# Stage A: the D_skip term moved onto the tensor engine as diagonal matmuls into YT, with the gate multiply moved from Pool to the vector engine

A Trainium2 kernel in raw Bass, reviewed for correctness before it was run.

## The reference

~~~python
import numpy as np
import jax
import jax.numpy as jnp
def _softmax(x, axis=-1):
    return jax.nn.softmax(x, axis=axis)
def _gelu(x):
    return jax.nn.gelu(x, approximate=True)
def _silu(x):
    return jax.nn.silu(x)
def _sigmoid(x):
    return jax.nn.sigmoid(x)
def _layernorm(x, axis=-1, eps=1e-05):
    m = jnp.mean(x, axis=axis, keepdims=True)
    v = jnp.var(x, axis=axis, keepdims=True)
    return (x - m) / jnp.sqrt(v + eps)
def _scatter_add(tgt, idx, src, axis=0):
    return tgt.at[idx].add(src)
def _segment_sum(src, seg, n):
    return jax.ops.segment_sum(src, seg, n)
kernel_name = 'mk_adaln_d1_jaxref_r4_543b01'
def setup_inputs(seed: int=0):
    np.random.seed(seed)
    _w = jnp.asarray
    def _L0_attn_setup():
        import jax, jax.numpy as jnp
        import numpy as np
        B, L, D, DIN, S, R, K = (2, 256, 256, 512, 16, 64, 4)
        key = jax.random.key(seed)
        ks = jax.random.split(key, 8)
        f = lambda k, sh, sc: jax.random.normal(k, sh, jnp.float32) * sc
        return {'x': f(ks[0], (B, L, D), 1.0), 'norm_w': jnp.ones((D,), jnp.float32), 'W_in': f(ks[1], (D, 2 * DIN), D ** (-0.5)), 'conv_w': f(ks[2], (DIN, 1, K), 0.5), 'conv_b': jnp.zeros((DIN,), jnp.float32), 'W_x': f(ks[3], (DIN, R + 2 * S), DIN ** (-0.5)), 'W_dt': f(ks[4], (R, DIN), R ** (-0.5)), 'b_dt': f(ks[5], (DIN,), 0.1), 'A_log': jnp.log(jnp.broadcast_to(jnp.arange(1, S + 1, dtype=jnp.float32), (DIN, S))), 'D_skip': jnp.ones((DIN,), jnp.float32), 'W_out': f(ks[6], (DIN, D), DIN ** (-0.5))}
    _L0_attn_in = _L0_attn_setup()
    def _L0_ffn_setup():
        import jax, jax.numpy as jnp
        import numpy as np
        E, K, D, F = (8, 2, 256, 1024)
        EPS = 1e-06
        B, S = (2, 256)
        key = jax.random.key(seed)
        ks = jax.random.split(key, 6)
        s_in = 1.0 / np.sqrt(D)
        s_mid = 1.0 / np.sqrt(F)
        return {'x': jax.random.normal(ks[0], (B, S, D), dtype=jnp.float32), 'Wg': jax.random.normal(ks[1], (D, E), dtype=jnp.float32) * s_in, 'gamma': jnp.ones((E, D), dtype=jnp.float32), 'beta': jnp.zeros((E, D), dtype=jnp.float32), 'W1': jax.random.normal(ks[2], (E, D, F), dtype=jnp.float32) * s_in, 'b1': jnp.zeros((E, F), dtype=jnp.float32), 'W2': jax.random.normal(ks[3], (E, F, D), dtype=jnp.float32) * s_mid, 'b2': jnp.zeros((E, D), dtype=jnp.float32)}
    _L0_ffn_in = _L0_ffn_setup()
    _L0_c = _w((lambda *s: np.random.randn(*s).astype(np.float32) * 0.05)(8, 256))
    _L0_wmod = _w((lambda *s: np.random.randn(*s).astype(np.float32) * 0.05)(256, 6 * 256) * 256 ** (-0.5))
    _d = {'L0_attn_x': _L0_attn_in['x'], 'L0_attn_norm_w': _L0_attn_in['norm_w'], 'L0_attn_W_in': _L0_attn_in['W_in'], 'L0_attn_conv_w': _L0_attn_in['conv_w'], 'L0_attn_conv_b': _L0_attn_in['conv_b'], 'L0_attn_W_x': _L0_attn_in['W_x'], 'L0_attn_W_dt': _L0_attn_in['W_dt'], 'L0_attn_b_dt': _L0_attn_in['b_dt'], 'L0_attn_A_log': _L0_attn_in['A_log'], 'L0_attn_D_skip': _L0_attn_in['D_skip'], 'L0_attn_W_out': _L0_attn_in['W_out'], 'L0_ffn_Wg': _L0_ffn_in['Wg'], 'L0_ffn_gamma': _L0_ffn_in['gamma'], 'L0_ffn_beta': _L0_ffn_in['beta'], 'L0_ffn_W1': _L0_ffn_in['W1'], 'L0_ffn_b1': _L0_ffn_in['b1'], 'L0_ffn_W2': _L0_ffn_in['W2'], 'L0_ffn_b2': _L0_ffn_in['b2'], 'L0_c': _L0_c, 'L0_wmod': _L0_wmod}
    _x0 = _d['L0_attn_x']
    _d['L0_attn_x'] = jax.random.normal(jax.random.fold_in(jax.random.key(seed), 1), (8, 512, 256), dtype=_x0.dtype)
    del _x0
    return _d
def reference(L0_attn_x, L0_attn_norm_w, L0_attn_W_in, L0_attn_conv_w, L0_attn_conv_b, L0_attn_W_x, L0_attn_W_dt, L0_attn_b_dt, L0_attn_A_log, L0_attn_D_skip, L0_attn_W_out, L0_ffn_Wg, L0_ffn_gamma, L0_ffn_beta, L0_ffn_W1, L0_ffn_b1, L0_ffn_W2, L0_ffn_b2, L0_c, L0_wmod):
    def _L0_attn_ref(x, norm_w, W_in, conv_w, conv_b, W_x, W_dt, b_dt, A_log, D_skip, W_out):
        import jax, jax.numpy as jnp
        import numpy as np
        B, L, D, DIN, S, R, K = (2, 256, 256, 512, 16, 64, 4)
        eps = 1e-05
        xn = x * jax.lax.rsqrt(jnp.mean(x * x, axis=-1, keepdims=True) + eps) * norm_w
        xz = xn @ W_in
        xi, z = jnp.split(xz, 2, axis=-1)
        xt = jnp.transpose(xi, (0, 2, 1))
        xc = jax.lax.conv_general_dilated(xt, conv_w, (1,), [(K - 1, 0)], feature_group_count=DIN)
        xc = jnp.transpose(xc, (0, 2, 1)) + conv_b
        xc = jax.nn.silu(xc)
        xd = xc @ W_x
        dt, Bm, Cm = jnp.split(xd, [R, R + S], axis=-1)
        dt = jax.nn.softplus(dt @ W_dt + b_dt)
        A = -jnp.exp(A_log)
        dA = jnp.exp(dt[..., None] * A)
        dBu = (dt * xc)[..., None] * Bm[:, :, None, :]
        def comb(c1, c2):
            a1, b1 = c1
            a2, b2 = c2
            return (a1 * a2, a2 * b1 + b2)
        _, h = jax.lax.associative_scan(comb, (dA, dBu), axis=1)
        y = jnp.einsum('blds,bls->bld', h, Cm) + D_skip * xc
        y = y * jax.nn.silu(z)
        return x + y @ W_out
    def _L0_ffn_ref(x, Wg, gamma, beta, W1, b1, W2, b2):
        import jax, jax.numpy as jnp
        import numpy as np
        E, K, D, F = (8, 2, 256, 1024)
        EPS = 1e-06
        B, S = (2, 256)
        orig_shape = x.shape
        xf = x.reshape(-1, orig_shape[-1])
        scores = xf @ Wg
        w, idx = jax.lax.top_k(scores, K)
        w = jax.nn.softmax(w, axis=-1)
        mu = jnp.mean(xf, axis=-1, keepdims=True)
        var = jnp.var(xf, axis=-1, keepdims=True)
        xhat = (xf - mu) * jax.lax.rsqrt(var + EPS)
        normed = xhat[None, :, :] * gamma[:, None, :] + beta[:, None, :]
        h = jax.nn.relu(jnp.einsum('end,edf->enf', normed, W1) + b1[:, None, :])
        out = jnp.einsum('enf,efd->end', h, W2) + b2[:, None, :] + xf[None, :, :]
        cw = jnp.sum(w[..., None] * jax.nn.one_hot(idx, E, dtype=w.dtype), axis=1)
        y = jnp.einsum('ne,end->nd', cw, out)
        return y.reshape(orig_shape)
    x = L0_attn_x
    mod = (_silu(L0_c) @ L0_wmod).reshape(L0_c.shape[0], 6, 1, -1)
    sa, ca, ga, sb, cb, gb = (mod[:, 0], mod[:, 1], mod[:, 2], mod[:, 3], mod[:, 4], mod[:, 5])
    ga = (2 * (ga >= 0) - 1) * jnp.maximum(jnp.abs(ga), 0.25)
    gb = (2 * (gb >= 0) - 1) * jnp.maximum(jnp.abs(gb), 0.25)
    h = _layernorm(x, axis=-1) * (1 + ca) + sa
    x = x + ga * _L0_attn_ref(h, L0_attn_norm_w, L0_attn_W_in, L0_attn_conv_w, L0_attn_conv_b, L0_attn_W_x, L0_attn_W_dt, L0_attn_b_dt, L0_attn_A_log, L0_attn_D_skip, L0_attn_W_out)
    h = _layernorm(x, axis=-1) * (1 + cb) + sb
    x = x + gb * _L0_ffn_ref(h, L0_ffn_Wg, L0_ffn_gamma, L0_ffn_beta, L0_ffn_W1, L0_ffn_b1, L0_ffn_W2, L0_ffn_b2)
    return x
_drawn_inputs = setup_inputs
def setup_inputs(seed=0):
    import zlib
    import numpy as np
    out = dict(_drawn_inputs(seed))
    spreads = {'L0_attn_norm_w': (1.0, 0.2),
     'L0_attn_conv_b': (0.0, 0.274),
     'L0_attn_D_skip': (1.0, 0.6),
     'L0_ffn_gamma': (1.0, 0.6),
     'L0_ffn_beta': (0.0, 0.664),
     'L0_ffn_b1': (0.0, 0.644),
     'L0_ffn_b2': (0.0, 0.464)}
    factors = {'L0_attn_b_dt': 4.999}
    for name, (base, spread) in spreads.items():
        noise = np.random.default_rng([zlib.crc32(name.encode()), seed]).standard_normal(out[name].shape)
        drawn = base * np.exp(spread * noise) if base else spread * noise
        out[name] = jnp.asarray(drawn.astype(out[name].dtype))
    for name, factor in factors.items():
        out[name] = (out[name] * factor).astype(out[name].dtype)
    return out
~~~

## The kernel before

This version passed the check below.

Parts that the change does not touch are left out, as marked.

~~~python
import concourse.bass as bass
from concourse import mybir
from contextlib import ExitStack
F32 = mybir.dt.float32
U32 = mybir.dt.uint32
I32 = mybir.dt.int32
ALU = mybir.AluOpType
ACT = mybir.ActivationFunctionType
AX = mybir.AxisListType
NB, L, D = 8, 512, 256
DIN, NS, R, K = 512, 16, 64, 4
E, F = 8, 1024
P = 128
NTOK = NB * L
CH = DIN // P
TI = L // P
DC = D // P
FC = F // P
XD = R + 2 * NS
NT = NTOK // P
NSLOT = 2 * NTOK // P + E
UNITS = NS * CH
PAD = K - 1
EARLY = 2
XW = D + 2 + D
YR = 4
CHUNK = 8
CHUNKS = 2 * NT // CHUNK
ONES_RING = 3
RING = 2 * CH
DA_RING = 2
LN_EPS, FFN_EPS = 1e-5, 1e-6
DT = TI // 2
P_LINKS, O_LINKS = 1, 10
def adaln_kernel(nc, x, norm_w, W_in, conv_w, conv_b, W_x, W_dt, b_dt, A_log, D_skip, W_out,
                 Wg, gamma, beta, W1, b1, W2, b2, cT, wmod, out):
    def dram(name, shape):
        return nc.dram_tensor(name, shape, F32, kind="Internal").ap()
# ... lines 39 to 44 left out
    with ctx:
        def sb(name, shape, dt=F32, stack=ctx):
            return stack.enter_context(nc.sbuf_tensor(name, shape, dt))
        def sem(name):
            return ctx.enter_context(nc.semaphore(name))
        ident = sb("ident", [P, P])
        oh = sb("oh", [P, 2, NT, E])
        wts = sb("wts", [P, NT, 2])
# ... lines 53 to 57 left out
        psum = ctx.enter_context(nc.psum_tensor("psum", [P, 8, 512], F32))
        T = psum[:, 0:2, :]
        dA = psum[:, 2:4, :]
        Q = psum[:, 4:6, :]
        MOD_PS = psum[:, 5:8, :]
        YT = psum[:, 4:8, :]
        stage_a(nc, ctx, sem, ident, oh, wts, T, dA, Q, MOD_PS, YT, mod_d, b_d, h_d, xhat_d, sum_d,
                x, norm_w, W_in, conv_w, conv_b, W_x, W_dt, b_dt, A_log, D_skip, W_out, Wg, cT, wmod)
        with ExitStack() as held:
# ... lines 67 to 74 left out
            stage_b(nc, sem, oh, row_x, row_y, pick0, pick1, tile_expert, psum,
                    w1_sb, w2_sb, b1_sb, b2_sb, gam, bet, W1, W2, b1, b2, gamma, beta, weights_in, s_we)
            stage_c(nc, sem, ident, row_x, row_y, pick0, pick1, tile_expert, psum, xhat_d, sum_d, out, w1_sb, w2_sb, b1_sb, b2_sb,
                    gam, bet, W1, W2, s_we)
def stage_a(nc, ctx, sem, ident, oh, wts, T, dA, Q, MOD_PS, YT, mod_d, b_d, h_d, xhat_d, sum_d,
            x, norm_w, W_in, conv_w, conv_b, W_x, W_dt, b_dt, A_log, D_skip, W_out, Wg, cT, wmod):
    with ExitStack() as own:
        def sb(name, shape, dt=F32):
            return own.enter_context(nc.sbuf_tensor(name, shape, dt))
        win = sb("win", [P, DC, 2 * DIN])
        wx = sb("wx", [P, CH, XD])
        wdt = sb("wdt", [R, DIN])
        wout = sb("wout", [P, CH, D])
        wg = sb("wg", [P, DC, E])
        nw = sb("nw", [P, DC])
        cw = sb("cw", [P, CH, K])
        cb = sb("cb", [P, CH])
        bdt = sb("bdt", [P, CH])
        dsk = sb("dsk", [P, CH])
        aneg = sb("aneg", [P, CH, NS])
        iota8 = sb("iota8", [P, E])
        mhalf = sb("mhalf", [P, TI])
        mone = sb("mone", [P, TI])
        xin = sb("xin", [P, TI, D])
        hmod = sb("hmod", [P, TI, D])
        xres = sb("xres", [P, TI, D])
        hres = sb("hres", [P, TI, D])
        modp = sb("modp", [P, 2, D])
        modo = sb("modo", [P, 4, D])
        xn = sb("xn", [P, TI, D])
        xnT = sb("xnT", [P, DC, L])
        xc = sb("xc", [P, 2, CH, L])
        sz = sb("sz", [P, 2, CH, L])
        xd = sb("xd", [XD, L])
        ct = sb("ct", [P, 2, TI, NS])
        dt = sb("dt", [P, 2, CH, L])
        u = sb("u", [P, 2, CH, L])
# ... lines 112 to 115 left out
        hc = sb("hc", [P, 2, DIN])
        gT = sb("gT", [P, CH, L])
        xfT = gT
        x1 = sb("x1", [P, TI, D])
        xf = sb("xf", [P, TI, D])
# ... lines 121 to 135 left out
        wmod_sb = hs[:, :, :, :].rearrange("p a c l -> p (a c l)")[:, 0:DC * 6 * D].rearrange("p (k n) -> p k n", k=DC)
        m8 = sz[0:NB, 0, :, :].rearrange("p c l -> p (c l)")[:, 0:6 * D]
        m8n = gT[0:NB, 0, 0:2 * D].rearrange("p (a d) -> p a d", a=2)
        zrow = hc[:, 0, 0:D]
        s_zero = sem("spare_rows_zeroed")
        s_w = sem("weights_loaded")
        s_ct = sem("c_loaded")
        s_id = sem("ident_steps")
        s_csilu = sem("c_silu")
        s_modps = sem("mod_ps")
# ... lines 146 to 165 left out
        s_z = sem("z_ready")
        s_zs = sem("z_silu_ready")
        s_tap = sem("conv_taps")
        s_xc = sem("xc_ready")
# ... lines 170 to 176 left out
        s_dtr = sem("dt_ps_read")
        s_dt = sem("dt_ready")
        s_u = sem("u_ready")
        s_br = [sem(f"brep_loaded{i}") for i in range(4)]
        s_dA = sem("dA_ready")
        s_dBu = sem("dBu_ready")
        s_scan = sem("scanned")
        s_tr = sem("states_transposed")
        s_y = sem("y_added")
        s_hc = sem("last_tile_times_c")
        s_acc = sem("last_tile_summed")
        s_yT = sem("yT_ps")
        s_g = sem("skip_added")
        s_gate = sem("gated")
        s_op = sem("out_ps")
        s_opr = sem("out_ps_read")
        s_x1 = sem("x1_ready")
        s_ln2r = sem("ln2_rstd")
        s_x1n = sem("x1_normalised")
        s_xfm = sem("xf_modulated")
        s_xf = sem("xf_stats")
        s_ln3r = sem("ln3_rstd")
        s_xh = sem("xhat_ready")
        s_xhst = sem("xhat_stored")
        s_xftp = sem("xfT_ps")
        s_xft = sem("xfT_ready")
        s_scp = sem("scores_ps")
# ... lines 204 to 210 left out
        BANK = (1, 0, 1, 0)
        XB, OB = 0, 1
# ... lines 213 to 215 left out
        def immediate(eng):
            eng.wait_ge(s_id, 2)
        def sequences(eng, prologue, body, epilogue):
            prologue()
            body(0, 0, False, True, True)
            with eng.Fori(0, (NB - 4) // 2) as turn:
                body(2 * turn + 1, 1, True, True, True)
                body(2 * turn + 2, 0, True, True, True)
            body(NB - 3, 1, True, True, True)
            body(NB - 2, 0, True, True, False)
            body(NB - 1, 1, True, False, False)
            epilogue()
        block = own.enter_context(nc.Block())
        @block.sync
        def _(sp):
# ... lines 231 to 233 left out
            for dst, src in ((win[:, :, :], W_in.rearrange("(k p) n -> p k n", p=P)),
# ... lines 235 to 237 left out
                             (nw[:, :], norm_w), (cw[:, :, :], conv_w), (cb[:, :], conv_b),
                             (bdt[:, :], b_dt), (dsk[:, :], D_skip), (aneg[:, :, :], A_log)):
                sp.dma_start(dst, src).then_inc(s_w, 16)
            sp.wait_ge(s_modr, 1)
# ... lines 242 to 313 left out
            sequences(sp, prologue, body, epilogue)
        @block.gpsimd
        def _(pool):
            pool.memset(zrow, 0.0)
# ... lines 318 to 320 left out
            pool.memset(eps[:, 1, :], FFN_EPS)
            pool.iota(iota8[:, :], [[1, E]], base=0, channel_multiplier=0, allow_small_or_imprecise_dtypes=True).then_inc(s_const, 1)
            pool.memset(ident[:, :], 0.0).then_inc(s_id, 1)
            pool.wait_ge(s_id, 1)
            pool.affine_select(out=ident[:, :], in_=ident[:, :], compare_op=ALU.not_equal, fill=1.0, base=0,
                               pattern=[[-1, P]], channel_multiplier=1).then_inc(s_id, 1)
            pl, ol = sem("pool_links_p"), sem("pool_links_o")
            def rstd_on(s, count, which, src, add, ready):
                nc.gpsimd.tensor_tensor(tmp[:, which, :], src, add, ALU.add).then_inc(s, 1)
                pool.wait_ge(s, count)
                return nc.gpsimd.tensor_tensor(rs[:, which, :], tmp[:, which, :], mhalf[:, :], ALU.pow).then_inc(ready, 1)
            def shift_on(s, count, which, ready):
                nc.gpsimd.tensor_tensor(nb[:, which, :], mv[:, which, :, 0], mone[:, :], ALU.mult).then_inc(s, 1)
                pool.wait_ge(s, count)
                nc.gpsimd.tensor_tensor(nb[:, which, :], nb[:, which, :], rs[:, which, :], ALU.mult).then_inc(ready, 1)
            def ln1(n):
                pool.wait_ge(s_ln1, n + 1)
                rstd_on(pl, 5 * n + 1, 0, mv[:, 0, :, 1], eps[:, 0, :], pl)
                shift_on(pl, 5 * n + 3, 0, s_ln1r)
            def p_mod(n):
                h = hmod[:, :, :]
                pool.wait_ge(s_hn, n + 1)
                nc.gpsimd.tensor_tensor(h, h, modp[:, 1, :].unsqueeze(1).to_broadcast([P, TI, D]), ALU.mult).then_inc(pl, 1)
                pool.wait_ge(pl, 5 * n + 4)
                nc.gpsimd.tensor_tensor(h, h, modp[:, 0, :].unsqueeze(1).to_broadcast([P, TI, D]), ALU.add).then_inc(s_h, 1)
            def rms(n):
                pool.wait_ge(s_sq, n + 1)
                rstd_on(pl, 5 * n + 5, 3, ssq[:, :], eps[:, 0, :], s_rms)
            def gate(n, p):
                pool.wait_ge(s_zs, n + 1)
                for c in range(CH):
                    pool.wait_ge(s_g, n * CH + c + 1)
                    nc.gpsimd.tensor_tensor(gT[:, c, :], gT[:, c, :], sz[:, p, c, :], ALU.mult).then_inc(s_gate, 1)
            def ln2(n):
                pool.wait_ge(s_x1, n + 1)
                rstd_on(ol, 7 * n + 1, 1, mv[:, 1, :, 1], eps[:, 0, :], ol)
                shift_on(ol, 7 * n + 3, 1, s_ln2r)
            def o_mod(n):
                pool.wait_ge(s_x1n, n + 1)
                nc.gpsimd.tensor_tensor(xf[:, :, :], xf[:, :, :], modo[:, 2, :].unsqueeze(1).to_broadcast([P, TI, D]), ALU.mult).then_inc(ol, 1)
                pool.wait_ge(ol, 7 * n + 4)
                nc.gpsimd.tensor_tensor(xf[:, :, :], xf[:, :, :], modo[:, 1, :].unsqueeze(1).to_broadcast([P, TI, D]), ALU.add).then_inc(s_xfm, 1)
            def ln3(n):
                pool.wait_ge(s_xf, n + 1)
                rstd_on(ol, 7 * n + 5, 2, mv[:, 2, :, 1], eps[:, 1, :], ol)
                shift_on(ol, 7 * n + 7, 2, s_ln3r)
            def base(n):
                pool.wait_ge(s_scaled, n + 1)
                nc.gpsimd.tensor_tensor(x1[:, :, :], x1[:, :, :], xf[:, :, :], ALU.add).then_inc(s_base, 1)
            def inputs(n, p, s):
                pool.wait_ge(s_br[s % 4], 16 * (n * (NS // 4) + s // 4 + 1))
                if s == 0:
                    pool.wait_ge(s_u, n + 1)
                for c in range(CH):
                    i = s * CH + c
                    after(pool, s_scan, n * UNITS + i - RING + 1)
                    nc.gpsimd.tensor_tensor(dBu[:, i % RING, :], u[:, p, c, :], brep[:, s % 4, :], ALU.mult).then_inc(s_dBu, 1)
            def prologue():
                for n in range(2):
                    ln1(n)
                    p_mod(n)
                    rms(n)
            def body(n, p, has_o, has_p, has_r):
                for s in range(NS):
                    inputs(n, p, s)
                    if has_o and s == 3:
                        gate(n - 1, 1 - p)
                    if has_r and s == 4:
                        ln1(n + 2)
                    if has_r and s == 6:
                        p_mod(n + 2)
                    if has_o and s == 7:
                        ln2(n - 1)
                    if has_o and s == 9:
                        o_mod(n - 1)
                    if has_o and s == 10:
                        ln3(n - 1)
                    if has_r and s == 11:
                        rms(n + 2)
# ... lines 400 to 408 left out
        def _(act):
# ... lines 410 to 450 left out
            def z_in(n, p, c):
                act.wait_ge(s_zp, n * CH + c + 1)
                nc.scalar.activation(sz[:, p, c, :], Q[:, BANK[c], :], ACT.Copy).then_inc(s_z, 1)
            def silu_x(n, p):
                act.wait_ge(s_tap, (n + 1) * CH * PAD)
                nc.scalar.activation(xc[:, p, :, :], xc[:, p, :, :], ACT.Silu).then_inc(s_xc, 1)
            def silu_z(n, p):
                act.wait_ge(s_z, n * CH + CH)
                nc.scalar.activation(sz[:, p, :, :], sz[:, p, :, :], ACT.Silu).then_inc(s_zs, 1)
            def exps_again():
                nc.scalar.preload_act_table_set("natural_log_exp_and_others")
            def xd_copy(n):
# ... lines 463 to 465 left out
                act.wait_ge(s_xd, n + 1)
                act.dma_start(b_d[bass.ds(n, 1), :, :].rearrange("a s l -> (a s) l"), xd[R:R + NS, :]).then_inc(s_bst, 16)
            def c_copy(n, p):
                act.wait_ge(s_cp, n + 1)
# ... lines 470 to 587 left out
            def epilogue():
                for k in range(2):
                    times_c(NB - 1, 1, NS - 1, k)
                o_norm(NB - 1)
                scores_in(NB - 1)
                o_xhat(NB - 1)
                top_exp(NB - 1)
            sequences(act, prologue, body, epilogue)
        @block.tensor
        def _(pe):
            pe.wait_ge(s_csilu, 1)
            for j in range(3):
                for k in range(DC):
                    last = nc.tensor.matmul(MOD_PS[0:NB, j, :], cts[:, k, :], wmod_sb[:, k, j * 512:(j + 1) * 512],
                                            start=(k == 0), stop=(k == DC - 1))
                last.then_inc(s_modps, 1)
            pe.wait_ge(s_id, 2)
            pe.wait_ge(s_w, 16 * 11)
            pe.wait_ge(s_m8, 3)
            def norm_t(n):
                pe.wait_ge(s_xn, n + 1)
                for c in range(DC):
                    for i in range(TI):
                        last = nc.tensor.transpose(Q[:, c, i * P:(i + 1) * P], xn[:, i, c * P:(c + 1) * P], ident[:, :])
                last.then_inc(s_xntp, 1)
            def in_proj_x(n, c, bank, taps):
                if c == 0:
                    pe.wait_ge(s_xnt, n + 1)
                after(pe, s_tap, taps)
                for k in range(DC):
                    last = nc.tensor.matmul(Q[:, bank, :], win[:, k, c * P:(c + 1) * P], xnT[:, k, :],
                                            start=(k == 0), stop=(k == DC - 1))
                last.then_inc(s_xip, 1)
            def in_proj_z(n, c):
# ... lines 622 to 625 left out
                for k in range(DC):
                    last = nc.tensor.matmul(Q[:, BANK[c], :], win[:, k, DIN + c * P:DIN + (c + 1) * P], xnT[:, k, :],
                                            start=(k == 0), stop=(k == DC - 1))
                last.then_inc(s_zp, 1)
            def x_proj(n, p):
                pe.wait_ge(s_xc, n + 1)
                for c in range(CH):
                    last = nc.tensor.matmul(Q[0:XD, XB, :], wx[:, c, :], xc[:, p, c, :],
                                            start=(c == 0), stop=(c == CH - 1))
                last.then_inc(s_xdp, 1)
            def c_t(n):
                pe.wait_ge(s_xd, n + 1)
                for i in range(TI):
                    last = nc.tensor.transpose(Q[:, XB, i * XD:(i + 1) * XD], xd[:, i * P:(i + 1) * P], ident[0:XD, 0:XD])
                last.then_inc(s_cp, 1)
            def dt_proj(n, c):
                if c == 1:
                    pe.wait_ge(s_c, n + 1)
                if c >= 2:
                    pe.wait_ge(s_dtr, n * CH + c - 1)
                nc.tensor.matmul(Q[:, BANK[c], :], wdt[:, c * P:(c + 1) * P], xd[0:R, :],
                                 start=True, stop=True).then_inc(s_dtp, 1)
            def states(n, s, i):
                if i == 0:
                    pe.wait_ge(s_scan, n * UNITS + CH * (s + 1))
                if i < DT:
                    after(pe, s_y, DT * (n * NS + s) + i)
                else:
                    after(pe, s_hc, 2 * (n * NS + s) + i - DT)
                for c in range(CH):
                    last = nc.tensor.transpose(T[:, i // DT, c * P:(c + 1) * P], hs[:, s % 2, c, i * P:(i + 1) * P], ident[:, :])
                last.then_inc(s_tr, 1)
            def add_up(n, s, k):
                pe.wait_ge(s_hc, 2 * (n * NS + s) + k + 1)
                if s == 0 and k == 0:
                    after(pe, s_g, n * CH)
                for c in range(CH):
                    last = nc.tensor.matmul(YT[:, DT + k, c * P:(c + 1) * P], hc[:, k, c * P:(c + 1) * P], ident[:, :],
                                            start=(s == 0 and c == 0), stop=(s == NS - 1), is_transpose=True,
                                            skip_group_check=True)
                last.then_inc(s_acc, 1)
            def y_t(n):
                pe.wait_ge(s_y, DT * NS * (n + 1))
                for i in range(DT):
                    for c in range(CH):
                        last = nc.tensor.transpose(YT[:, i, c * P:(c + 1) * P], y[:, i, c * P:(c + 1) * P], ident[:, :])
                last.then_inc(s_yT, 1)
            def out_proj(n, projected, i):
                if i == 0:
                    pe.wait_ge(s_gate, (n + 1) * CH)
                    after(pe, s_xnt, projected)
                    pe.wait_ge(s_oload, 48 * (n + 1))
                if i == 2:
                    pe.wait_ge(s_opr, 2 * n + 1)
                at = slice((i % 2) * D, (i % 2 + 1) * D)
                nc.tensor.matmul(Q[:, OB, at], ident[:, :], hres[:, i, :], start=True, stop=False)
                for c in range(CH):
                    last = nc.tensor.matmul(Q[:, OB, at], gT[:, c, i * P:(i + 1) * P], wout[:, c, :], start=False, stop=(c == CH - 1))
                last.then_inc(s_op, 1)
            def xf_t(n):
                pe.wait_ge(s_xfm, n + 1)
                for c in range(DC):
                    for i in range(TI):
                        last = nc.tensor.transpose(Q[:, c, i * P:(i + 1) * P], xf[:, i, c * P:(c + 1) * P], ident[:, :])
                last.then_inc(s_xftp, 1)
            def scores(n):
                pe.wait_ge(s_xft, n + 1)
                for i in range(TI):
                    for c in range(DC):
                        last = nc.tensor.matmul(Q[:, XB, i * E:(i + 1) * E], xfT[:, c, i * P:(i + 1) * P], wg[:, c, :],
                                                start=(c == 0), stop=(c == DC - 1))
                last.then_inc(s_scp, 1)
# ... lines 698 to 702 left out
                c_t(0)
                for c in range(CH):
                    dt_proj(0, c)
                for c in range(CH):
                    in_proj_z(0, c)
            def body(n, p, has_o, has_p, has_r):
                if has_o:
                    pe.wait_ge(s_z, (n + 1) * CH)
                    y_t(n - 1)
                for s in range(NS):
                    states(n, s, 0)
                    states(n, s, 2)
                    if has_p and s == 1:
                        if has_o:
                            pe.wait_ge(s_g, n * CH)
                        else:
                            pe.wait_ge(s_z, CH)
                        norm_t(n + 1)
                    if has_p and s in (2, 3, 4, 5):
                        in_proj_x(n + 1, s - 2, XB, (n + 1) * CH * PAD + PAD * (s - 2))
                    if has_p and s == 7:
                        x_proj(n + 1, 1 - p)
                    if has_p and s == 8:
                        c_t(n + 1)
                    if has_o and s == 9:
                        after(pe, s_c, n + 2 if has_p else n + 1)
                        xf_t(n - 1)
# ... lines 730 to 745 left out
                    if has_p and s == 9:
                        dt_proj(n + 1, 0)
                    if has_p and s == 10:
                        dt_proj(n + 1, 2)
                    if has_p and s == 12:
                        in_proj_z(n + 1, 1)
                    if has_p and s == 13:
                        in_proj_z(n + 1, 3)
                    add_up(n, s, 1)
            def epilogue():
                pe.wait_ge(s_scr, NB - 1)
                y_t(NB - 1)
                for i in range(TI):
                    out_proj(NB - 1, NB, i)
                xf_t(NB - 1)
                scores(NB - 1)
            sequences(pe, prologue, body, epilogue)
        @block.vector
        def _(dve):
            own_p, own_o = sem("dve_links_p"), sem("dve_links_o")
            count = {"p": 0, "o": 0}
            def link(ins, kind, n):
                s, per = (own_p, P_LINKS) if kind == "p" else (own_o, O_LINKS)
                ins.then_inc(s, 1)
                count[kind] += 1
# ... lines 771 to 782 left out
            for m in (1, 4):
                then(nc.vector.tensor_scalar(m6[:, m, :], m6[:, m, :], 1.0, None, ALU.add))
            for m in (2, 5):
                a, b = m8n[:, 0, :], m8n[:, 1, :]
                then(nc.vector.tensor_scalar(a, m6[:, m, :], -1.0, None, ALU.mult))
                then(nc.vector.tensor_tensor(a, a, m6[:, m, :], ALU.max))
                then(nc.vector.tensor_scalar(b, m6[:, m, :], 0.0, 2.0, ALU.is_ge, ALU.mult))
                then(nc.vector.tensor_scalar(b, b, -1.0, None, ALU.add))
                then(nc.vector.tensor_scalar(a, a, 0.25, None, ALU.max))
                then(nc.vector.tensor_tensor(m6[:, m, :], a, b, ALU.mult))
            nc.vector.tensor_copy(tif[0:1, 0, 0:1], m6[0:1, 0, 0:1]).then_inc(s_modr, 1)
            dve.wait_ge(s_const, 1)
            dve.wait_ge(s_w, 16 * 11)
            dve.wait_ge(s_modst, 16)
            def carrier():
                nc.vector.memset(spare[:, :], 0.0)
            def stats(kind, n, src, which, ready):
                for i in range(TI):
                    last = nc.vector.bn_stats(bs[:, which, i, :], src[:, i, :])
                link(last, kind, n)
                carrier()
                for i in range(TI):
                    last = nc.vector.bn_aggr(mv[:, which, i, :], bs[:, which, i, :])
                last.then_inc(ready, 1)
            def p_stats(n):
                dve.wait_ge(s_pload, 32 * (n + 1))
                after(dve, s_ln1r, n)
                stats("p", n, xin, 0, s_ln1)
            def conv(n, p, c, bank):
                dve.wait_ge(s_xi, n * CH + c + 1)
                for k in range(PAD):
                    late = PAD - k
                    if k > 0:
                        dve.wait_ge(s_tap, (n * CH + c) * PAD + k)
                    nc.vector.scalar_tensor_tensor(xc[:, p, c, late:], Q[:, bank, 0:L - late], cw[:, c, k:k + 1], xc[:, p, c, late:],
                                                   ALU.mult, ALU.add).then_inc(s_tap, 1)
            def dt_sum(n, p):
                dve.wait_ge(s_sp, n + 1)
                nc.vector.tensor_tensor(dt[:, p, :, :], dt[:, p, :, :], u[:, p, :, :], ALU.add).then_inc(s_dt, 1)
            def dt_x(n, p):
                dve.wait_ge(s_dt, n + 1)
                nc.vector.tensor_tensor(u[:, p, :, :], dt[:, p, :, :], xc[:, p, :, :], ALU.mult).then_inc(s_u, 1)
            def scan(n, s, c):
                i = s * CH + c
                if c == 0 and s >= 2:
                    dve.wait_ge(s_tr, n * UNITS + TI * (s - 1))
                elif c == 0:
                    after(dve, s_tr, (n - 1) * UNITS + TI * (NS - 1 + s))
                dve.wait_ge(s_dA, n * UNITS + i + 1)
                dve.wait_ge(s_dBu, n * UNITS + i + 1)
                nc.vector.tensor_tensor_scan(hs[:, s % 2, c, :], dA[:, i % DA_RING, :], dBu[:, i % RING, :], 0.0,
                                             ALU.mult, ALU.add).then_inc(s_scan, 1)
            def add_y(n, p, s, i):
                dve.wait_ge(s_tr, n * UNITS + TI * s + 2 * i + 1)
                c_s = ct[:, p, i, s:s + 1]
                if s == 0:
                    after(dve, s_yT, n)
                    ins = nc.vector.tensor_scalar(y[:, i, :], T[:, 0, :], c_s, None, ALU.mult)
                else:
                    dve.wait_ge(s_y, DT * (n * NS + s - 1) + i + 1)
                    ins = nc.vector.scalar_tensor_tensor(y[:, i, :], T[:, 0, :], c_s, y[:, i, :], ALU.mult, ALU.add)
                ins.then_inc(s_y, 1)
            def o_skip(n, p):
                dve.wait_ge(s_yT, n + 1)
                dve.wait_ge(s_acc, 2 * NS * (n + 1))
                for c in range(CH):
                    def by_tile(v):
                        return v.rearrange("p (i t) -> p i t", i=TI)
                    nc.vector.scalar_tensor_tensor(by_tile(gT[:, c, :]), by_tile(xc[:, p, c, :]), dsk[:, c:c + 1],
                                                   YT[:, :, c * P:(c + 1) * P], ALU.mult, ALU.add).then_inc(s_g, 1)
            def o_resid_half(n, half):
                dve.wait_ge(s_op, TI * n + 2 * half + 2)
                if half == 0:
                    after(dve, s_bast, 16 * n)
                at = slice(2 * half, 2 * half + 2)
                nc.vector.tensor_tensor(x1[:, at, :], modo[:, 0, :].unsqueeze(1).to_broadcast([P, 2, D]),
                                        Q[:, OB, :].rearrange("p (i d) -> p i d", d=D), ALU.mult).then_inc(s_opr, 1)
            def o_resid(n):
                dve.wait_ge(s_opr, 2 * n + 2)
                link(nc.vector.tensor_tensor(x1[:, :, :], x1[:, :, :], xres[:, :, :], ALU.add), "o", n)
                stats("o", n, x1, 1, s_x1)
            def o_stats(n):
# ... lines 865 to 884 left out
            def o_base(n):
                dve.wait_ge(s_ve, n + 1)
                w1, w2 = wts[:, bass.ds(n * TI, TI), 0], wts[:, bass.ds(n * TI, TI), 1]
                link(nc.vector.tensor_scalar(vd[:, 2, :], vd[:, 1, :], 1.0, None, ALU.add), "o", n)
                link(nc.vector.reciprocal(vd[:, 2, :], vd[:, 2, :]), "o", n)
                link(nc.vector.tensor_tensor(vd[:, 1, :], vd[:, 1, :], vd[:, 2, :], ALU.mult), "o", n)
                nc.vector.tensor_copy(w1, vd[:, 2, :])
                nc.vector.tensor_copy(w2, vd[:, 1, :])
                link(nc.vector.tensor_tensor(vd[:, 3, :], vd[:, 1, :], vd[:, 2, :], ALU.add), "o", n)
                dve.wait_ge(s_xh, n + 1)
                for i in range(TI):
                    last = nc.vector.scalar_tensor_tensor(xf[:, i, :], xf[:, i, :], vd[:, 3, i:i + 1], modo[:, 3, :],
                                                          ALU.mult, ALU.mult)
                last.then_inc(s_scaled, 1)
            def prologue():
# ... lines 900 to 906 left out
            def body(n, p, has_o, has_p, has_r):
# ... lines 908 to 910 left out
                def next_scan(s, c):
                    if s + 1 < NS:
                        scan(n, s + 1, c)
                    elif has_p:
                        scan(n + 1, 0, c)
                for s in range(NS):
                    next_scan(s, 0)
                    add_y(n, p, s, 0)
                    next_scan(s, 1)
                    next_scan(s, 2)
                    add_y(n, p, s, 1)
                    next_scan(s, 3)
                    if has_o and s == 0:
                        o_skip(n - 1, 1 - p)
                    if has_r and s == 1:
                        p_stats(n + 2)
                    if has_p and s in (2, 3, 4, 5):
                        conv(n + 1, 1 - p, s - 2, XB)
                    if has_o and s == 3:
                        o_resid_half(n - 1, 0)
                    if has_o and s == 5:
                        o_resid_half(n - 1, 1)
                        o_resid(n - 1)
                    if has_o and s == 8:
                        o_stats(n - 1)
                    if has_o and s == 9:
                        o_scores(n - 1)
                    if has_o and s == 10:
                        o_top(n - 1)
                    if has_o and s == 11:
                        o_base(n - 1)
                    if has_p and s == 12:
                        dt_sum(n + 1, 1 - p)
                    if has_p and s == 13:
                        dt_x(n + 1, 1 - p)
                counted(P_LINKS * has_r, O_LINKS * has_o)
            def epilogue():
                o_skip(NB - 1, 1)
                dve.wait_ge(s_zs, NB)
                for c in range(CH):
                    dve.wait_ge(s_g, (NB - 1) * CH + c + 1)
                    nc.vector.tensor_tensor(gT[:, c, :], gT[:, c, :], sz[:, 1, c, :], ALU.mult).then_inc(s_gate, 1)
                o_resid_half(NB - 1, 0)
                o_resid_half(NB - 1, 1)
                o_resid(NB - 1)
                o_stats(NB - 1)
                o_scores(NB - 1)
                o_top(NB - 1)
                o_base(NB - 1)
            sequences(dve, prologue, body, epilogue)
def load_weights(eng, s_we, k, w1_sb, w2_sb, W1, W2):
    e = k // 2
    if k % 2 == 0:
        eng.dma_start(w1_sb[:, e * DC:(e + 1) * DC, :], W1[e].rearrange("(k p) f -> p k f", p=P)).then_inc(s_we, 16)
    else:
        eng.dma_start(w2_sb[:, e * FC:(e + 1) * FC, :], W2[e].rearrange("(k p) d -> p k d", p=P)).then_inc(s_we, 16)
def stage_b(nc, sem, oh, row_x, row_y, pick0, pick1, tile_expert, psum,
            w1_sb, w2_sb, b1_sb, b2_sb, gam, bet, W1, W2, b1, b2, gamma, beta, s_wts, s_we):
    with ExitStack() as own:
        def sb(name, shape, dt=F32):
            return own.enter_context(nc.sbuf_tensor(name, shape, dt))
# ... lines 972 to 1009 left out
        ON_ACT = (1, 4, 7)
        PLACE = psum[:, 2, 0:NSLOT]
# ... lines 1012 to 1053 left out
        def _(pe):
# ... lines 1055 to 1057 left out
            nc.tensor.matmul(psum[:, 0, 0:NT * E], before[:, :], m, start=True, stop=True)
            nc.tensor.matmul(psum[:, 1, 0:NT * E], ones[:, :], m, start=True, stop=True).then_inc(s_cnt, 1)
            for c in range(CHUNKS):
                if c in ON_ACT:
# ... lines 1062 to 1070 left out
        def _(dve):
# ... lines 1072 to 1076 left out
            def over_tiles(v):
                return v.unsqueeze(1).to_broadcast([P, NT, E])
            nc.vector.tensor_tensor(mask[:, :, :], oh[:, 0, :, :], oh[:, 1, :, :], ALU.add).then_inc(s_mask, 1)
            dve.wait_ge(s_k, 2)
            dve.wait_ge(s_cnt, 1)
# ... lines 1082 to 1131 left out
def stage_c(nc, sem, ident, row_x, row_y, pick0, pick1, tile_expert, psum, xhat_d, sum_d, out, w1_sb, w2_sb, b1_sb, b2_sb,
            gam, bet, W1, W2, s_we):
    XR = 4
    with ExitStack() as own:
        def sb(name, shape, dt=F32):
            return own.enter_context(nc.sbuf_tensor(name, shape, dt))
# ... lines 1138 to 1144 left out
        X_PS = psum[:, 0, 0:DC * P].rearrange("p (k t) -> p k t", k=DC)
        H_PS = psum[:, 2:6, :].rearrange("p (a b) (f t) -> p a (b f) t", a=2, t=P)
        Y_PS = psum[:, 6:8, 0:D]
# ... lines 1148 to 1160 left out
        TURN = 4
# ... lines 1162 to 1184 left out
        def _(pool):
# ... lines 1186 to 1189 left out
            def scatter(j):
# ... lines 1191 to 1193 left out
                pool.indirect_dma_start(sum_d, bass.IndirectOffsetOnAxis(ap=row_y[:, j:j + 1], axis=0),
                                        ysb[:, j % YR, :], None, compute_op=ALU.add).then_inc(s_st[j % YR], 16)
            for j in range(XR):
                gather(j)
# ... lines 1198 to 1256 left out
        def _(dve):
            def x_in(j, r, e):
                dve.wait_ge(s_xtp, j + 1)
                nc.vector.tensor_scalar(weight[:, r:r + 1], xg[:, r, D:D + 1], pick0[:, bass.ds(j, 1)], None, ALU.mult).then_inc(s_pick, 1)
                after(dve, s_hp, j - 1)
                for k in range(DC):
# ... lines 1263 to 1266 left out
                nc.vector.scalar_tensor_tensor(weight[:, r:r + 1], xg[:, r, D + 1:D + 2], pick1[:, bass.ds(j, 1)], weight[:, r:r + 1],
                                               ALU.mult, ALU.add).then_inc(s_weight, 1)
            def h_in(j, r, e):
                dve.wait_ge(s_hp, j + 1)
# ... lines 1271 to 1275 left out
            def y_in(j, r, e, group):
                dve.wait_ge(s_yp, j + 1)
                after(dve, s_st[r], 16 * group)
                nc.vector.tensor_tensor(ysb[:, r, :], Y_PS[:, r % 2, :],
                                        b2_sb[:, bass.ds(e, 1), :].rearrange("p a d -> p (a d)"), ALU.add).then_inc(s_yb, 1)
                dve.wait_ge(s_weight, j + 1)
                dve.wait_ge(s_yb, j + 1)
                nc.vector.scalar_tensor_tensor(ysb[:, r, :], ysb[:, r, :], weight[:, r:r + 1], xg[:, r, D + 2:XW],
                                               ALU.mult, ALU.mult).then_inc(s_ys, 1)
            def expert(j):
                return dve.value_load(tile_expert[0:1, bass.ds(j, 1)], min_val=0, max_val=E - 1)
# ... lines 1287 to 1301 left out
def kernel(**inputs):
# ... lines 1303 to 1332 left out
    args = {k[3:]: nc.dram_tensor(k, v.shape, mybir.dt.from_np(v.dtype), kind="ExternalInput").ap()
            for k, v in arrays.items()}
    out = nc.dram_tensor("out", (NTOK, D), F32, kind="ExternalOutput").ap()
# ... lines 1336 to 1339 left out
~~~

## The change

The skip term D_skip*xc is no longer added by a vector-engine pass over YT. Diagonal matrices `dskd` are built once from `ident` and `dsk`, and the tensor engine accumulates `dskd.T @ xc` on top of the transposed scan output already in PSUM. The vector engine then reads YT once, multiplies by silu(z) and writes `gT`. This removes Pool's gate pass and one trip of `gT` through SBUF, and `s_gate` takes over the ordering role of the old `s_g`.

~~~diff
--- before.py
+++ after.py
@@ -90,8 +90,9 @@
         cw = sb("cw", [P, CH, K])
         cb = sb("cb", [P, CH])
         bdt = sb("bdt", [P, CH])
         dsk = sb("dsk", [P, CH])
+        dskd = sb("dskd", [P, CH, P])
         aneg = sb("aneg", [P, CH, NS])
         iota8 = sb("iota8", [P, E])
         mhalf = sb("mhalf", [P, TI])
         mone = sb("mone", [P, TI])
@@ -185,10 +186,11 @@
         s_y = sem("y_added")
         s_hc = sem("last_tile_times_c")
         s_acc = sem("last_tile_summed")
         s_yT = sem("yT_ps")
-        s_g = sem("skip_added")
+        s_skip = sem("skip_added")
         s_gate = sem("gated")
+        s_dskd = sem("skip_diagonals")
         s_op = sem("out_ps")
         s_opr = sem("out_ps_read")
         s_x1 = sem("x1_ready")
         s_ln2r = sem("ln2_rstd")
@@ -345,13 +347,8 @@
                 nc.gpsimd.tensor_tensor(h, h, modp[:, 0, :].unsqueeze(1).to_broadcast([P, TI, D]), ALU.add).then_inc(s_h, 1)
             def rms(n):
                 pool.wait_ge(s_sq, n + 1)
                 rstd_on(pl, 5 * n + 5, 3, ssq[:, :], eps[:, 0, :], s_rms)
-            def gate(n, p):
-                pool.wait_ge(s_zs, n + 1)
-                for c in range(CH):
-                    pool.wait_ge(s_g, n * CH + c + 1)
-                    nc.gpsimd.tensor_tensor(gT[:, c, :], gT[:, c, :], sz[:, p, c, :], ALU.mult).then_inc(s_gate, 1)
             def ln2(n):
                 pool.wait_ge(s_x1, n + 1)
                 rstd_on(ol, 7 * n + 1, 1, mv[:, 1, :, 1], eps[:, 0, :], ol)
                 shift_on(ol, 7 * n + 3, 1, s_ln2r)
@@ -382,10 +379,8 @@
                     rms(n)
             def body(n, p, has_o, has_p, has_r):
                 for s in range(NS):
                     inputs(n, p, s)
-                    if has_o and s == 3:
-                        gate(n - 1, 1 - p)
                     if has_r and s == 4:
                         ln1(n + 2)
                     if has_r and s == 6:
                         p_mod(n + 2)
@@ -603,8 +598,9 @@
                 last.then_inc(s_modps, 1)
             pe.wait_ge(s_id, 2)
             pe.wait_ge(s_w, 16 * 11)
             pe.wait_ge(s_m8, 3)
+            pe.wait_ge(s_dskd, 1)
             def norm_t(n):
                 pe.wait_ge(s_xn, n + 1)
                 for c in range(DC):
                     for i in range(TI):
@@ -657,9 +653,9 @@
                 last.then_inc(s_tr, 1)
             def add_up(n, s, k):
                 pe.wait_ge(s_hc, 2 * (n * NS + s) + k + 1)
                 if s == 0 and k == 0:
-                    after(pe, s_g, n * CH)
+                    after(pe, s_gate, n * CH)
                 for c in range(CH):
                     last = nc.tensor.matmul(YT[:, DT + k, c * P:(c + 1) * P], hc[:, k, c * P:(c + 1) * P], ident[:, :],
                                             start=(s == 0 and c == 0), stop=(s == NS - 1), is_transpose=True,
                                             skip_group_check=True)
@@ -669,8 +665,15 @@
                 for i in range(DT):
                     for c in range(CH):
                         last = nc.tensor.transpose(YT[:, i, c * P:(c + 1) * P], y[:, i, c * P:(c + 1) * P], ident[:, :])
                 last.then_inc(s_yT, 1)
+            def add_skip(n, p):
+                pe.wait_ge(s_acc, 2 * NS * (n + 1))
+                for i in range(TI):
+                    for c in range(CH):
+                        last = nc.tensor.matmul(YT[:, i, c * P:(c + 1) * P], dskd[:, c, :], xc[:, p, c, i * P:(i + 1) * P],
+                                                start=False, stop=True, skip_group_check=True)
+                last.then_inc(s_skip, 1)
             def out_proj(n, projected, i):
                 if i == 0:
                     pe.wait_ge(s_gate, (n + 1) * CH)
                     after(pe, s_xnt, projected)
@@ -711,11 +714,13 @@
                     y_t(n - 1)
                 for s in range(NS):
                     states(n, s, 0)
                     states(n, s, 2)
+                    if has_o and s == 0:
+                        add_skip(n - 1, 1 - p)
                     if has_p and s == 1:
                         if has_o:
-                            pe.wait_ge(s_g, n * CH)
+                            pe.wait_ge(s_gate, n * CH)
                         else:
                             pe.wait_ge(s_z, CH)
                         norm_t(n + 1)
                     if has_p and s in (2, 3, 4, 5):
@@ -754,8 +759,9 @@
                     add_up(n, s, 1)
             def epilogue():
                 pe.wait_ge(s_scr, NB - 1)
                 y_t(NB - 1)
+                add_skip(NB - 1, 1)
                 for i in range(TI):
                     out_proj(NB - 1, NB, i)
                 xf_t(NB - 1)
                 scores(NB - 1)
@@ -793,8 +799,12 @@
             nc.vector.tensor_copy(tif[0:1, 0, 0:1], m6[0:1, 0, 0:1]).then_inc(s_modr, 1)
             dve.wait_ge(s_const, 1)
             dve.wait_ge(s_w, 16 * 11)
             dve.wait_ge(s_modst, 16)
+            dve.wait_ge(s_id, 2)
+            for c in range(CH):
+                last = nc.vector.tensor_scalar(dskd[:, c, :], ident[:, :], dsk[:, c:c + 1], None, ALU.mult)
+            last.then_inc(s_dskd, 1)
             def carrier():
                 nc.vector.memset(spare[:, :], 0.0)
             def stats(kind, n, src, which, ready):
                 for i in range(TI):
@@ -841,16 +851,16 @@
                 else:
                     dve.wait_ge(s_y, DT * (n * NS + s - 1) + i + 1)
                     ins = nc.vector.scalar_tensor_tensor(y[:, i, :], T[:, 0, :], c_s, y[:, i, :], ALU.mult, ALU.add)
                 ins.then_inc(s_y, 1)
-            def o_skip(n, p):
-                dve.wait_ge(s_yT, n + 1)
-                dve.wait_ge(s_acc, 2 * NS * (n + 1))
+            def o_gate(n, p):
+                dve.wait_ge(s_skip, n + 1)
+                dve.wait_ge(s_zs, n + 1)
                 for c in range(CH):
                     def by_tile(v):
                         return v.rearrange("p (i t) -> p i t", i=TI)
-                    nc.vector.scalar_tensor_tensor(by_tile(gT[:, c, :]), by_tile(xc[:, p, c, :]), dsk[:, c:c + 1],
-                                                   YT[:, :, c * P:(c + 1) * P], ALU.mult, ALU.add).then_inc(s_g, 1)
+                    nc.vector.tensor_tensor(by_tile(gT[:, c, :]), by_tile(sz[:, p, c, :]), YT[:, :, c * P:(c + 1) * P],
+                                            ALU.mult).then_inc(s_gate, 1)
             def o_resid_half(n, half):
                 dve.wait_ge(s_op, TI * n + 2 * half + 2)
                 if half == 0:
                     after(dve, s_bast, 16 * n)
@@ -920,9 +930,9 @@
                     next_scan(s, 2)
                     add_y(n, p, s, 1)
                     next_scan(s, 3)
                     if has_o and s == 0:
-                        o_skip(n - 1, 1 - p)
+                        o_gate(n - 1, 1 - p)
                     if has_r and s == 1:
                         p_stats(n + 2)
                     if has_p and s in (2, 3, 4, 5):
                         conv(n + 1, 1 - p, s - 2, XB)
@@ -944,13 +954,9 @@
                     if has_p and s == 13:
                         dt_x(n + 1, 1 - p)
                 counted(P_LINKS * has_r, O_LINKS * has_o)
             def epilogue():
-                o_skip(NB - 1, 1)
-                dve.wait_ge(s_zs, NB)
-                for c in range(CH):
-                    dve.wait_ge(s_g, (NB - 1) * CH + c + 1)
-                    nc.vector.tensor_tensor(gT[:, c, :], gT[:, c, :], sz[:, 1, c, :], ALU.mult).then_inc(s_gate, 1)
+                o_gate(NB - 1, 1)
                 o_resid_half(NB - 1, 0)
                 o_resid_half(NB - 1, 1)
                 o_resid(NB - 1)
                 o_stats(NB - 1)
~~~

## The check

The check is the build for the chip, then a run in the instruction-level simulator with its race detector on. The run must end, and the outputs must be finite and agree with the reference within bounds. The ways it can end:

A. it passes
B. a data race: two accesses to the same memory (SBUF, PSUM or DRAM) that nothing orders, a PSUM bank conflict among them
C. a semaphore race: a wait that different increments can meet, or an increment or clear that is not ordered with a wait and can change what the wait sees
D. deadlock or hang: instructions wait on each other for ever, whether the build finds the cycle, the simulator stops, or the run times out
E. NaN or inf turns up in an output or on the way
F. wrong values: finite, but they differ from the reference by more than the check allows
G. a read of memory that was never written or still holds another tile's data, or an access out of bounds
H. the build refuses the kernel: no space, an operand or instruction that the hardware rules do not allow, or a check of the builder such as low-precision accumulation
I. the chip stops the program with an error

## The review, before the run

**PSUM written-bits under `add_skip` (highest risk).** `add_skip` issues 16 matmuls with `start=False` into `YT[:, i, c*P:(c+1)*P]`. Each adds only where the written-bit of its columns is set and overwrites where it is clear. The four YT banks (psum 4 to 7) are filled in two different ways.

- Banks 6 and 7 (i = 2, 3) come from `add_up`, with `start=(s == 0 and c == 0)`. There is one clear per bank per sequence, and then all four column blocks set their bits. At `add_skip` all 512 columns are set, so it adds correctly.
- Banks 4 and 5 (i = 0, 1) come from `y_t`, which issues four plain `nc.tensor.transpose` calls per bank. Each is a complete group of its own and so carries the start flag. The Trainium skill's PSUM page says a starting matmul clears the bits of the whole 2 KiB bank, not just its own columns, and leaves the data alone.

Tracing bank 4:
- c=0 sets columns 0–127.
- c=1 clears the bank and sets 128–255.
- c=2 clears it and sets 256–383.
- c=3 clears it and sets 384–511.

The data of all four blocks is there, but only c=3 has its bits. `add_skip` for c=0, 1, 2 therefore replaces y with `D_skip*xc`. Only c=3 gets the sum.

This was harmless before, because `o_skip` added on the vector engine, which ignores the bits.

The version that passed shows that the simulator follows the bank-wide clear. `add_up` at s=0, c=1..3 uses `start=False` over the previous sequence's sums, and comes out right only if the c=0 start cleared those columns. If instead `stop=True` closed the bits, `add_skip` would overwrite even more. `skip_group_check=True` removes the simulator's objection.

Effect: in every sequence, tokens 0–255 and channels 0–383 lose the scan output, 6 of 16 blocks. All values stay finite. The error passes through `wout`, `ga` (magnitude at least 0.25), the second layernorm and top-2 routing, so it is far above rounding.

**Ordering of YT.** `y_t`, `add_up` and `add_skip` are all on the tensor engine, in order. `o_gate` waits `s_skip >= n+1`, which follows all of them. `norm_t` (banks 4, 5) and the next `add_up` (banks 6, 7) wait `s_gate >= n*CH`. Safe.

**xc reuse.** `add_skip(n-1)` reads `xc[:, 1-p]` at s=0. Its next writers follow `in_proj_x(n+1)` at s=2 or later, behind `add_skip` in the same queue. Safe.

**gT/xfT reuse.** `o_gate(n-1)` follows `s_skip`, which follows `scores(n-2)` on the tensor engine. Safe.

**sz.** The read follows `s_zs`. `out_proj` waits `s_gate` before the later `in_proj_z`, which precedes the overwriting `z_in`. Safe.

**Counts.** `s_gate` rises by CH per sequence, 32 in all, now from one engine only. `s_skip` rises by 1 per sequence, 8 in all. `s_dskd` rises once. No visible use of `s_g` remains.

**Deadlock.** `add_skip` sits between `states(n,0,2)` and the remaining states. Its only wait, `s_acc >= 2*NS*n`, is already met by its own queue. The vector engine now waits `s_zs` at s=0, where Pool waited at s=3. This is safe if `silu_z(n-1)` runs in an earlier body, as the silu table grouping suggests; that placement is not shown.

**Operands and space.** `dskd` is diagonal, K and M are both channels, N is tokens, and the layout matches the transposed y. The `tensor_tensor` has a single PSUM input. `dskd` takes 2 KiB per partition; the visible buffers plus inferred sizes come to roughly 180 KiB. `dskd` is written after `s_w` and `s_id >= 2` and read after `s_dskd`.

**Least trusted place:** `add_skip` with `start=False` on the two banks that `y_t` filled with four separately starting transposes.

Chances: A 7%, B 2%, C 1%, D 3%, E 1%, F 83%, G 1%, H 2%, I 0%.

Forecast: F.

## The result

The version gave wrong values.

~~~text
output 0 (8, 512, 256): relative error 1.122e-01 (under 2e-2 is asked for); farthest at (4, 98, 215): -1.2318401336669922 for -4.370345115661621
~~~

## Why

**The fault.** `add_skip` adds to PSUM with `start=False` in banks where most written-bits are clear. Where a bit is clear, such a matmul overwrites. Banks 4 and 5 (`YT[:, 0]` and `YT[:, 1]`) are filled by `y_t` with

`last = nc.tensor.transpose(YT[:, i, c * P:(c + 1) * P], y[:, i, c * P:(c + 1) * P], ident[:, :])`

There are four such transposes per bank. By the Trainium skill's PSUM page, a starting matmul clears the bits of the whole 2 KiB bank over the quadrants it writes, and leaves the data.

**Each plain transpose starts a group.** `states` rewrites the same columns of `T` for every state, and `norm_t` rewrites `Q`. `add_up` shows that a transposing matmul with `start=False` does accumulate, since its sixteen-state sums rely on it. If plain transposes did not start, and closing a group did not clear bits, those reused banks would hold running sums and the earlier version could not have passed.

**The trace for one bank.**
- c=0 sets columns 0–127.
- c=1 clears the bank and sets 128–255.
- c=2 clears it and sets 256–383.
- c=3 clears it and sets 384–511.

All 512 columns hold y, but only the last 128 have their bits. `add_skip` then replaces y by `D_skip*xc` for c=0, 1, 2 and adds only for c=3.

Banks 6 and 7 differ. `add_up` uses `start=(s == 0 and c == 0)`, so one clear is followed by four blocks that set their bits, and by the same rule the add works there. By this trace six of sixteen blocks per sequence lose the scan output: tokens 0–255, channels 0–383.

**From there to the message.** `o_gate` multiplies the damaged YT by silu(z). `out_proj` mixes all channels through `wout`, so any output column of those tokens can be wrong. The later layernorm and routing work per token. The farthest element, `(4, 98, 215)`, lies at token 98, in tile 0 and so in bank 4. The values are finite and ordered, so only the comparison objects, at 1.122e-01 against 2e-2.

The earlier version had the same bit state after `y_t`, but `o_skip` added the term on the vector engine, which ignores the bits.

**Repair.** None is shown. The smallest one that the evidence supports, not run, gives `y_t` the form that `add_up` already uses:

~~~python
last = nc.tensor.matmul(YT[:, i, c * P:(c + 1) * P], y[:, i, c * P:(c + 1) * P], ident[:, :],
                        start=(c == 0), stop=False, is_transpose=True,
                        skip_group_check=True)
~~~

c=0 clears the bank once. The other three blocks find clear bits, overwrite and set them. `add_skip` then finds all 512 columns set and adds. On the reading above this would cure the cause. The moved gate, `s_gate`, `s_dskd` and the construction of `dskd` need no change for this fault.

**Not settled.** One element's position fits the account but does not prove the count of six blocks. What `stop=True` does in the simulator is not shown. If it closed a group by clearing bits, `add_skip` would overwrite in banks 6 and 7 too, and their `stop` would need changing as well. No run separates the two readings; both put the fault in accumulating after closed or cleared groups.

## On a chip

Yes, the chip would give wrong values too: the Trainium skill's PSUM page reports, measured on trn2, that a second starting matmul in a bank and quadrant makes the first group's next non-starting matmul overwrite, with no error raised. It also reports that an fp32 transpose sets the bits, which fits the trace; this kernel itself was not run on a chip.

## The review in hindsight

The review named both the cause and the letter. The deciding step was to follow the written-bits through the four transposes of `y_t` instead of following only the data, and to set that against `add_up`, whose single start per bank leaves every column set. It then argued from the earlier, passing version that the simulator clears a whole bank: `add_up` at s=0 for c=1..3 comes out right only if its c=0 start cleared those columns, or if `stop` clears bits, which it also weighed.

One link was asserted rather than shown: "Each is a complete group of its own and so carries the start flag." The call names no start argument. The code does support the link, because `states` rewrites `T` with plain transposes for every state and the earlier version passed, while `add_up` shows that a transposing matmul without start accumulates.

## What to carry to other kernels

When an add moves from the vector engine to an accumulating matmul, trace the written-bits of every bank it lands in, because the earlier consumer ignored them. Several starting matmuls or fp32 transposes that write different columns of one bank over the same quadrants leave all their data but only the last one's bits, so a later `start=False` matmul overwrites the rest. If something will be added afterwards, check that in each bank and quadrant the first one issued starts and no later one does. A transpose of 1- or 2-byte elements does not fit this scheme on trn2, because it clears the bank's bits whatever its flag. Treat `skip_group_check=True` as a sign that this trace has to be done by hand.
